# A change to a kernel

A Trainium2 kernel in raw Bass. Each change is traced through the code before it is run; then its result is given, and at the end why.

## The inputs

The reference program's inputs, by name, type and shape:

~~~text
L0_attn_x: float32 [4, 512, 1024]
L0_attn_w_qkv: float32 [1536, 1024]
L0_attn_b_qkv: float32 [1536]
L0_attn_w_o: float32 [1024, 1024]
L0_attn_b_o: float32 [1024]
L0_ffn_gate_w: float32 [8, 1024]
L0_ffn_base_w: float32 [1024, 1024]
L0_ffn_base_b: float32 [1024]
L0_ffn_lora_A: float32 [8, 16, 1024]
L0_ffn_lora_B: float32 [8, 1024, 16]
~~~

## The kernel

This version passes the check below. Parts that the changes do not touch are left out, as marked.

~~~python
from contextlib import ExitStack
import concourse.bass as bass
from concourse import mybir
F32 = mybir.dt.float32
F32R = mybir.dt.float32r
ALU = mybir.AluOpType
ACT = mybir.ActivationFunctionType
AX_X = mybir.AxisListType.X
P = 128
D = 1024
KC = D // P
BATCH, SEQ = 4, 512
NT = BATCH * SEQ // P
TT = SEQ // P
HEADS, KV, HD = 32, 8, 32
REP = HEADS // KV
NG = BATCH * KV
EXP, RANK = 8, 16
ER = EXP * RANK
AGW = EXP + ER
FW = AGW + D
EPS = 1e-5
SCALING = 2.0
INV_SQRT_HD = float(HD) ** -0.5
HALF = 512
MASKED = -1.0e30
# ... lines 27 to 32 stand in the diff
QCOLS = 2 * PAIRS * P
VD = KV * HD
QKV = QCOLS + VD
USES = PAIRS + 2
EVACS = 4 * PAIRS + TT
KROWS = 3 * HD
XRING = 3
SLOTS = 4
PIECE = 384
NPIECE = OUT_SPLIT // PIECE
WO_LOADS = 8
WO_LOAD = OUT_SPLIT // WO_LOADS
# ... lines 45 to 48 left out
SUMS = 4
FIRST = [SCORES.index((kc, kc)) for kc in range(TT)]
FFN_ORDER = (6, 0, 1, 3, 4, 2, 5, 7)
# ... lines 52 to 60 stand in the diff
             "V0 V1 V2 V3 D".split()]
ROW_BANKS = (0, 1, 2, 7)
SHORT = NG - 3
PRIME_AT, PRIME_STEP = 13, 3
EARLY = (("R", 0), ("R", 1), ("T", 0), ("R", 2))
def ring_units():
    step = [(what[0], int(what[1:] or 0)) for what in ORDER if what[0] in "RT"]
    units = [("R", 0, i, i % 2) for i in range(NR)]
    for n in range(-1, NG):
        order = list(EARLY) + [unit for unit in step if unit not in EARLY] if n == 0 else step
        for at, (kind, i) in enumerate(order):
            group = n + 2 if kind == "R" else n + 1
            if group < NG:
                early = n < 0 or n == 0 and at < len(EARLY)
                units.append((kind, group, i, (NR + at) % 2 if early else ROW_BANKS[at % len(ROW_BANKS)]))
# ... lines 76 to 80 left out
    at = [u[:3] for u in RING].index(unit)
# ... lines 82 to 90 left out
def wait(eng, sem, value):
    if value > 0:
        eng.wait_ge(sem, value)
def tile_after(b, p):
    if b == 0:
# ... lines 96 to 103 stand in the diff
    v_scratch = nc.dram_tensor("v_scratch", [NT, P, VD], F32).ap()
    att_scratch = nc.dram_tensor("att_scratch", [BATCH, KV, P, SEQ], F32).ap()
    den_scratch = nc.dram_tensor("den_scratch", [BATCH, KV, REP, SEQ], F32).ap()
    inv_scratch = nc.dram_tensor("inv_scratch", [BATCH, KV, REP, SEQ], F32).ap()
    with ExitStack() as ctx:
        arena_bytes, arena_at = 212800, 16512
        ctx.enter_context(nc.sbuf_tensor("arena", [P, arena_bytes], mybir.dt.uint8))
        start = arena_at + 128
        limit = arena_at + arena_bytes
        def sem(name):
            return ctx.enter_context(nc.semaphore(name))
        class Map:
            def __init__(self, at, size=None):
                self.at = at
                self.end = limit if size is None else at + size
# ... lines 119 to 125 left out
                return t
        m = Map(start)
# ... lines 128 to 133 stand in the diff
        ln_ve = [m(f"ln_ve{j}", [P, 1]) for j in range(LN)]
        ln_mm = [m(f"ln_mm{j}", [P, 1]) for j in range(LN)]
# ... lines 136 to 147 left out
        e_size = XRING * D * 4
# ... lines 149 to 155 left out
        for j, at in enumerate((c_at, d_at)):
# ... lines 157 to 160 left out
        x_first = [m(f"x_first{j}", [P, D]) for j in range(TT)]
        m = Map(e_at, e_size)
        x_ring = [m(f"x_ring{j}", [P, D]) for j in range(XRING)]
# ... lines 164 to 178 left out
        bf_row = m("bf_row", [P, D])
# ... lines 180 to 219 left out
        x1 = [m(f"x1_{j}", [P, D]) for j in range(2)] + [x1_last]
# ... lines 221 to 227 left out
        before = m("before", [P, EXP, EXP])
# ... lines 229 to 240 left out
        bank = [ctx.enter_context(nc.psum_tensor(f"bank{i}", [P, HALF], F32)) for i in range(8)]
# ... lines 242 to 275 left out
        shift_sb = sem("shift_sb")
# ... lines 277 to 297 left out
        res_loaded = [sem(f"res_loaded{j}") for j in range(X1)]
# ... lines 299 to 306 left out
        xt2_ready = sem("xt2_ready")
        ffn_ps = sem("ffn_ps")
# ... lines 309 to 313 left out
        lora_ps = sem("lora_ps")
        z_step = sem("z_step")
        z_scale = sem("z_scale")
        z_norm = sem("z_norm")
        out_stored = sem("out_stored")
# ... lines 319 to 328 left out
        def pairs_stored(eng, last):
            for j in range(2):
                eng.wait_ge(qk_stored[j], 32 * ((last - j) // 2 + 1))
# ... lines 332 to 347 left out
        def _(sp):
            def load_first(t):
                sp.dma_start(x_first[t][:], x[t]).then_inc(first_loaded[t], 16)
            def load_wq(c, j):
                cols = slice(WQ_FIRST * j, WQ_FIRST if j == 0 else QKV)
                sp.dma_start(wq_raw[:, c, cols], w_qkv[:, c, cols]).then_inc(wq_loaded[j][c], 16)
            def load_x(t):
                r = (t - TT) % XRING
                wait(sp, xt_ps, t - XRING + 1 if t >= TT + XRING else 0)
# ... lines 357 to 382 left out
            def load_group(n):
# ... lines 384 to 392 left out
                cols = slice(REP * SEQ * (g % 2), REP * SEQ * (g % 2) + REP * SEQ)
# ... lines 394 to 397 left out
                sp.dma_start(q_dst[0:2 * HD, :], q[:, cols]).then_inc(qk_loaded[s], 16)
                sp.dma_start(q_dst[2 * HD:KROWS, :], q[0:HD, cols]).then_inc(qk_loaded[s], 16)
# ... lines 400 to 410 left out
            def load_shift(n):
                s = n % SLOTS
                sp.wait_ge(shift_sb, n + 1)
                for i, part in enumerate((shift_h, shift_l)):
                    dst = q_t[s][KROWS + i:KROWS + i + 1, :, :].bitcast(F32)
                    sp.dma_start(dst, part[n % 2][:].bitcast(F32)).then_inc(shift_loaded[s], 16)
            def load_out(i):
                cols = slice(WO_LOAD * i, WO_LOAD * (i + 1))
                sp.wait_ge(proj_ps, PROJECTED)
                sp.dma_start(wo_raw[:, cols], w_out[:, cols]).then_inc(wo_loaded[i], 16)
# ... lines 421 to 426 left out
            def load_sums(b):
                sp.wait_ge(den_stored, 16 * KV * (b + 1))
                wait(sp, inv_stored, 16 * b)
# ... lines 430 to 433 left out
            for b in range(BATCH):
                for p in range(PAIRS):
# ... lines 436 to 442 left out
                    if t is not None and t + XRING < NT:
                        load_x(t + XRING)
# ... lines 445 to 450 stand in the diff
            def load_ffn(c):
                sp.dma_start(wf_raw[c][:], w_ffn[:, c, :]).then_inc(wf_loaded[c], 16)
# ... lines 453 to 462 left out
            def load_inverses(t):
# ... lines 464 to 466 left out
                elif t == 1:
                    sp.wait_ge(row_max, NR * NG)
                    sp.wait_ge(score_ps, NS * (NG - 1))
                elif t == 2:
# ... lines 471 to 478 left out
            def load_res(t):
                if t == 0:
                    sp.wait_ge(att_stored[0], 16 * (NG // 2))
                elif t == 1:
                    sp.wait_ge(den_stored, 16 * NG)
                    sp.wait_ge(att_stored[1], 16 * (NG // 2))
                elif t >= X1:
# ... lines 486 to 492 stand in the diff
                if n >= KV and n % KV == 1:
                    load_sums(n // KV - 1)
# ... lines 495 to 504 left out
                if n == WO_LOADS + 3:
                    sp.dma_start(bf_row[:], b_ffn[0].partition_broadcast(P)).then_inc(late_loaded, 16)
# ... lines 507 to 539 left out
            store_att(NG - 1)
            store_den(NG - 1)
            load_res(1)
# ... lines 543 to 551 stand in the diff
                    load_inverses(t + 2)
# ... lines 553 to 559 stand in the diff
        @block.gpsimd
        def _(pool):
            def scale_and_shift(j, count, before_it):
                nc.gpsimd.tensor_tensor(ln_rs[j][:], ln_ve[j][:], minus_half[:], ALU.pow).then_inc(count, 1)
                pool.wait_ge(count, before_it + 1)
                nc.gpsimd.tensor_tensor(ln_nm[j][:], ln_mm[j][:], ln_rs[j][:], ALU.mult).then_inc(count, 1)
# ... lines 566 to 568 left out
            def rope_pair(b, p):
# ... lines 570 to 576 left out
                nc.gpsimd.tensor_tensor(r[:, 1, 0, :], r[:, 1, 0, :], r[:, 1, 1, :], ALU.add).then_inc(rope_sum, 1)
# ... lines 578 to 585 left out
            for b in range(BATCH):
                for p in range(PAIRS):
                    rope_pair(b, p)
                    t = tile_after(b, p)
                    if t is not None and t + 2 < NT:
                        scale1(t + 2)
            def scale_y(t):
                pool.wait_ge(y_step, 13 * t + 7)
                wait(pool, y_norm, 2 * t)
# ... lines 595 to 601 left out
            def add_keys(n, i, total, a, b):
                pool.wait_ge(prob_ready, NS * n + b + 1)
                if i == 0:
                    wait(pool, den_ps, n - 1)
                elif i == 1:
# ... lines 607 to 610 left out
                first = total if a is None else prob[n % 2][:, a, :, :]
                nc.gpsimd.tensor_tensor(total, first, prob[n % 2][:, b, :, :], ALU.add).then_inc(prob_summed, 1)
            def piece_lo(i):
                cols = slice(PIECE * i, PIECE * (i + 1))
                pool.wait_ge(wo_hi, i + 1)
                nc.gpsimd.tensor_tensor(wo_l[:, cols], wo_raw[:, cols], wo_h[:, cols].bitcast(F32), ALU.subtract
# ... lines 617 to 632 left out
                    piece_lo(n - 1)
            def scale_x1(t):
                pool.wait_ge(y_step, 13 * t + 13)
                scale_and_shift(0, y_scale, 4 * t + 2)
            def scale_z(t):
                pool.wait_ge(z_step, 9 * t + 8)
                scale_and_shift(1, z_scale, 2 * t)
            scale_x1(0)
            for t in range(NT + 1):
                if t > 0:
                    scale_z(t - 1)
# ... lines 644 to 647 left out
        def _(act):
            def normalise1(t):
                j = t % LN
                act.wait_ge(ln1_norm, 2 * t + 2)
                nc.scalar.activation(x_in(t)[:], x_in(t)[:], ACT.Identity, bias=ln_nm[j][:], scale=ln_rs[j][:]
                                     ).then_inc(xn_ready, 1)
            def transposed1(t):
                b, tt = t // TT, t % TT
                wait(act, proj_ps, 2 * USES * (b - 1))
                act.wait_ge(xt_ps, t + 1)
                for h in range(2):
                    last = nc.scalar.copy(xt_h[b % 2][:, 4 * h:4 * h + 4, P * tt:P * tt + P],
                                          xt_bank(t, h)[:].rearrange("p (c t) -> p c t", t=P))
                last.then_inc(xt_hi, 1)
            def wq_to_hi(c, j):
                cols = slice(WQ_FIRST * j, WQ_FIRST if j == 0 else QKV)
                act.wait_ge(wq_loaded[j][c], 16)
                nc.scalar.copy(wq_h[:, c, cols], wq_raw[:, c, cols]).then_inc(wq_hi, 1)
# ... lines 666 to 694 left out
            def shift_to_hi(n):
                act.wait_ge(shift_ps, n + 1)
                if n >= 2:
                    act.wait_ge(shift_loaded[(n - 2) % SLOTS], 32 * ((n - 2) // SLOTS + 1))
                nc.scalar.activation(shift_h[n % 2][:], shift_bank(n)[0:REP * TT, 0:P], ACT.Copy, scale=-1.0
                                     ).then_inc(shift_hi, 1)
            for b in range(BATCH):
                for p in range(PAIRS):
# ... lines 703 to 706 left out
                    if b == BATCH - 1 and p == 2:
                        shift_to_hi(0)
            shift_to_hi(1)
            def piece_hi(i):
                cols = slice(PIECE * i, PIECE * (i + 1))
                act.wait_ge(wo_loaded[(PIECE * (i + 1) - 1) // WO_LOAD], 16)
                nc.scalar.copy(wo_h[:, cols], wo_raw[:, cols]).then_inc(wo_hi, 1)
            def exps(n, i):
                if i == 0:
                    if n == 0:
                        act.wait_ge(proj_ps, PROJECTED)
                    wait(act, pv_ps, n - 1)
                    wait(act, den_ps, n - 1)
# ... lines 720 to 724 left out
                nc.scalar.activation(prob[n % 2][:, i, :, :].rearrange("p h q -> p (h q)"),
                                     score_bank(n, i)[:], ACT.Exp, scale=INV_SQRT_HD
                                     ).then_inc(prob_ready, 1)
            def split_att(t):
                act.wait_ge(att_scaled, t + 1)
                wait(act, o_ps, 2 * t)
                nc.scalar.copy(at_h[:], at_raw[:]).then_inc(at_hi, 1)
            def split_ffn(i):
                c = FFN_ORDER[i]
                act.wait_ge(wf_loaded[c], 16)
                nc.scalar.copy(wf_h[c][:], wf_raw[c][:]).then_inc(wf_hi, 1)
            def copy_values(n):
                act.wait_ge(pv_ps, n + 1)
                wait(act, att_stored[n % 2], 16 * (n // 2))
                nc.scalar.copy(att[n % 2][:], bank[6][:]).then_inc(att_ready, 1)
            def copy_sums(n):
                act.wait_ge(den_ps, n + 1)
                wait(act, den_stored, 16 * n)
                nc.scalar.copy(den_sb[:], den_bank(n)[:]).then_inc(den_ready, 1)
            for n in range(NG):
                exps(n, 0)
                exps(n, 1)
                if n == NG - 1:
                    split_ffn(1)
# ... lines 749 to 767 stand in the diff
                    exps(n, i)
                if n == NG - 5:
                    split_ffn(0)
            def normalise_y(t):
                act.wait_ge(y_scale, 4 * t + 2)
                nc.scalar.activation(y[:], y[:], ACT.Identity, bias=ln_nm[0][:], scale=ln_rs[0][:]
                                     ).then_inc(y_norm, 1)
            def normalise_x1(t):
                act.wait_ge(y_scale, 4 * t + 4)
                nc.scalar.activation(y[:], x1[t % X1][:], ACT.Identity, bias=ln_nm[0][:], scale=ln_rs[0][:]
                                     ).then_inc(y_norm, 1)
            def transposed2(t):
                act.wait_ge(xt2_ps, t + 1)
                for h in range(2):
                    nc.scalar.copy(xt2_h[:, 4 * h:4 * h + 4, :].rearrange("p c t -> p (c t)"), bank[2 + h][:]
                                   ).then_inc(xt2_hi, 1)
            def gate(t):
                act.wait_ge(gate_step, 12 * t + 2)
                nc.scalar.activation(gate_e[:], logit[:], ACT.Exp, bias=neg_top[:]).then_inc(gate_exp, 1)
            def low_to_sbuf(t):
                act.wait_ge(low_ps, t + 1)
# ... lines 789 to 807 stand in the diff
            for t in range(NT + 1):
                if t == NT - 1:
                    low_to_sbuf(t - 1)
                if 1 <= t < NT:
                    transposed2(t)
# ... lines 813 to 819 stand in the diff
                    split_att(t + 2)
                if t + 1 < NT:
                    normalise_x1(t + 1)
# ... lines 823 to 825 left out
        def _(dve):
            def statistics(src, j, count, before_it):
# ... lines 828 to 836 stand in the diff
            def stats1(t):
                x_wait(dve, t)
                wait(dve, xn_ready, t - LN + 1)
                statistics(x_in(t), t % LN, ln1_step, 5 * t)
            def lo1(t):
                b, tt = t // TT, t % TT
                dve.wait_ge(xt_hi, t + 1)
                for h in range(2):
                    part = (slice(None), slice(4 * h, 4 * h + 4), slice(P * tt, P * tt + P))
                    last = nc.vector.tensor_tensor(
                        xt_l[b % 2][part], xt_bank(t, h)[:].rearrange("p (c t) -> p c t", t=P),
                        xt_h[b % 2][part].bitcast(F32), ALU.subtract)
                last.then_inc(xt_ready, 1)
            def wq_to_lo(c, j):
                cols = slice(WQ_FIRST * j, WQ_FIRST if j == 0 else QKV)
                dve.wait_ge(wq_hi, KC * j + c + 1)
                nc.vector.tensor_tensor(wq_l[:, c, cols], wq_raw[:, c, cols], wq_h[:, c, cols].bitcast(F32),
                                        ALU.subtract).then_inc(wq_ready, 1)
            def rope_half(b, p, i):
# ... lines 856 to 859 left out
                half = bank[2 + 2 * (u % 3) + i]
                bias = bias_qk[:, 2 * p + i:2 * p + i + 1]
                dve.wait_ge(proj_ps, 2 * u + i + 1)
                for j, factor in enumerate((cos_sb, sin_sb) if i == 0 else (sin_sb, cos_sb)):
                    nc.vector.scalar_tensor_tensor(out=r[:, j, i, :], in0=half[:], scalar=bias, in1=factor[:],
                                                   op0=ALU.add, op1=ALU.mult).then_inc(evac, 1)
            def v_bias(t):
# ... lines 867 to 869 left out
                wait(dve, v_stored[t % 2], 16 * (t // 2))
                nc.vector.tensor_tensor(v_out[t % 2][:], bank[2 + 2 * (u % 3) + tt % 2][:, 0:VD], bias_v[:], ALU.add
                                        ).then_inc(evac, 1)
            def maxima(n, i):
# ... lines 874 to 878 left out
                if i == 0:
                    wait(dve, shift_ps, n - 1)
                for at, h in enumerate(heads):
                    row = row_bank(n, i)[:, w * at:w * at + w]
                    last = nc.vector.tensor_tensor_reduce(
                        out=row, in0=row, in1=row_mask[:, SEQ - w:SEQ], scale=1.0, scalar=LOWEST,
                        op0=ALU.add, op1=ALU.max, accum_out=row_top[n % 2][:, h, qb:qb + 1])
                last.then_inc(row_max, 1)
            def shift_lo(n):
                dve.wait_ge(shift_hi, n + 1)
                nc.vector.scalar_tensor_tensor(out=shift_l[n % 2][:], in0=shift_bank(n)[0:REP * TT, 0:P], scalar=-1.0,
                                               in1=shift_h[n % 2][:].bitcast(F32), op0=ALU.mult, op1=ALU.subtract
                                               ).then_inc(shift_sb, 1)
# ... lines 892 to 913 left out
            for b in range(BATCH - 1):
                for p in range(PAIRS):
# ... lines 916 to 918 left out
                    if t is not None:
# ... lines 920 to 927 left out
            for p in range(PAIRS):
                for i in range(2):
                    for c in range(KC):
                        for kind, n, j in primed_after(p, i, c):
                            if kind == "R":
                                maxima(n, j)
                            if (kind, n, j) == ("R", 1, 3):
                                shift_lo(0)
                    rope_half(b, p, i)
            v_bias(TT * b)
            maxima(2, 0)
            v_bias(TT * b + 1)
# ... lines 940 to 947 left out
            def scale_att(t):
                dve.wait_ge(att_loaded, 16 * (t + 1))
                dve.wait_ge(inv_loaded, 16 * REP * (t + 1))
                nc.vector.tensor_tensor(at_raw[:], at_raw[:], inverses(t)[:], ALU.mult
# ... lines 952 to 955 left out
            def project_bias(t, n):
                if n == 0:
                    wait(dve, xt2_ps, t)
                dve.wait_ge(o_ps, 2 * t + n + 1)
                cols = slice(HALF * n, HALF * n + HALF)
                nc.vector.tensor_tensor(y[:, cols], bank[n][:], bo_row[:, cols], ALU.add).then_inc(y_step, 1)
            def y_statistics(t):
                dve.wait_ge(y_step, 13 * t + 2)
                statistics(y, 0, y_step, 13 * t + 2)
            def residual1(t):
                s, r = 13 * t, t % X1
                dve.wait_ge(res_loaded[r], 16 * (t // X1) + 16)
                dve.wait_ge(y_norm, 2 * t + 1)
# ... lines 969 to 976 stand in the diff
                        xt2_l[:, part, :].rearrange("p c t -> p (c t)"), bank[2 + h][:],
                        xt2_h[:, part, :].rearrange("p c t -> p (c t)").bitcast(F32), ALU.subtract
                        ).then_inc(xt2_ready, 1)
            def gate(t):
# ... lines 981 to 983 left out
                dve.wait_ge(ffn_ps, 3 * t + 1)
                step(nc.vector.tensor_copy(logit[:], bank[4][:, 0:EXP]))
# ... lines 986 to 992 left out
                step(nc.vector.tensor_tensor(equal[:], equal[:], before[:], ALU.mult))
                dve.wait_ge(gate_step, s + 5)
                step(nc.vector.tensor_tensor(later[:], later[:], equal[:], ALU.add))
                dve.wait_ge(gate_step, s + 6)
                step(nc.vector.tensor_reduce(rank[:], later[:], AX_X, ALU.add))
                dve.wait_ge(gate_step, s + 7)
                dve.wait_ge(gate_exp, t + 1)
                step(nc.vector.scalar_tensor_tensor(out=gate_w[:], in0=rank[:], scalar=1.5, in1=gate_e[:],
                                                    op0=ALU.is_lt, op1=ALU.mult))
                dve.wait_ge(gate_step, s + 8)
                step(nc.vector.tensor_reduce(gate_s[:], gate_w[:], AX_X, ALU.add))
# ... lines 1004 to 1006 left out
                step(nc.vector.tensor_scalar(gate_w[:], gate_w[:], gate_r[:], SCALING, ALU.mult, ALU.mult))
                dve.wait_ge(gate_step, s + 11)
                wait(dve, low_ps, t)
                step(nc.vector.tensor_tensor(low[:], bank[4][:, EXP:AGW].rearrange("p (e r) -> p e r", r=RANK),
                                             gate_w[:].unsqueeze(2).broadcast_to([P, EXP, RANK]), ALU.mult))
            def low_lo(t):
# ... lines 1013 to 1041 stand in the diff
                nc.vector.tensor_tensor(wf_l[c][:], wf_raw[c][:], wf_h[c][:].bitcast(F32), ALU.subtract
                                        ).then_inc(wf_ready, 1)
            def sum_last(n):
                wait(dve, den_ps, n - 1)
                dve.wait_ge(prob_ready, NS * n + SCORES.index((1, 3)) + 1)
                p = prob[n % 2]
                nc.vector.tensor_tensor(key_sum[n % 2][:, 1, :, :], p[:, SCORES.index((0, 3)), :, :],
                                        p[:, SCORES.index((1, 3)), :, :], ALU.add).then_inc(last_summed, 1)
            for n in range(NG):
                after = n + 2 < NG
                def maxima_of(*units):
                    if after:
# ... lines 1054 to 1064 stand in the diff
                maxima_of(6, 7, 8)
                if n < NG - 1:
                    sum_last(n)
                if n == NG - 3:
                    scale_att(0)
                maxima_of(9, 10)
# ... lines 1071 to 1088 left out
            lo2(0)
            split_ffn(5)
            split_ffn(6)
            split_ffn(7)
# ... lines 1093 to 1103 stand in the diff
                if 0 < t < NT - 2:
                    scale_att(t + 2)
                if t + 1 < NT:
                    project_bias(t + 1, 1)
                    y_statistics(t + 1)
# ... lines 1109 to 1115 stand in the diff
                if t == 0:
                    dve.wait_ge(y_scale, 4 * (t + 1) + 4)
                if t + 2 < NT:
# ... lines 1119 to 1126 left out
        def _(pe):
# ... lines 1128 to 1132 left out
            def transpose1(t):
# ... lines 1134 to 1136 left out
                for c in range(KC):
                    last = nc.tensor.transpose(xt_bank(t, c // 4)[:, P * (c % 4):P * (c % 4) + P],
                                               x_in(t)[:, P * c:P * c + P], ident[:])
                last.then_inc(xt_ps, 1)
            def project_chunk(b, p, i, c):
                cols = slice(P * (2 * p + i), P * (2 * p + i) + P)
                dst = bank[2 + 2 * ((USES * b + p) % 3) + i]
                return product(dst[:], wq_h[:, c, cols], wq_l[:, c, cols], xt_h[b % 2][:, c, :], xt_l[b % 2][:, c, :],
                               c == 0, c == KC - 1)
            def project_pair(b, p):
# ... lines 1147 to 1149 left out
                wait(pe, evac, evacs(u - 2) if u >= 3 else 0)
                for i in range(2):
                    for c in range(KC):
                        last = project_chunk(b, p, i, c)
                        if c == KC - 1:
                            last.then_inc(proj_ps, 1)
                        if b == BATCH - 1:
                            for kind, n, j in primed_after(p, i, c):
# ... lines 1158 to 1161 left out
            def project_v(b, tt):
# ... lines 1163 to 1166 left out
                for c in range(KC):
                    last = product(bank[2 + 2 * (u % 3) + tt % 2][:, 0:VD], xt_h[b % 2][:, c, rows],
                                   xt_l[b % 2][:, c, rows], wq_h[:, c, QCOLS:QKV], wq_l[:, c, QCOLS:QKV],
                                   c == 0, c == KC - 1)
                last.then_inc(proj_ps, 1)
            def ring_free(kind, n, i):
                before_it = ring_before((kind, n, i))
                if before_it is None:
                    wait(pe, evac, EVACS * BATCH if n >= 2 else 0)
                elif before_it[0] == "R":
                    pe.wait_ge(row_max, NR * before_it[1] + before_it[2] + 1)
                else:
                    pe.wait_ge(shift_sb, before_it[1] + 1)
            def row_scores(n, i):
# ... lines 1181 to 1189 left out
                for at, h in enumerate(heads):
                    last = mm(dst[:, w * at:w * at + w], q_t[s][0:KROWS, h, P * qb:P * qb + P], k_t[s][0:KROWS, 0:w],
                              start=(at == 0), stop=True, skip_group_check=True)
                last.then_inc(row_ps, 1)
# ... lines 1194 to 1198 left out
            def scores(n, i):
# ... lines 1200 to 1206 left out
                wait(pe, prob_ready, NS * n + i - 2)
# ... lines 1208 to 1211 left out
            def weigh(n, kc):
                b, g = n // KV, n % KV
                if kc == 0:
                    wait(pe, den_ready, min(n, NG - 2))
# ... lines 1216 to 1218 left out
                first, last_of = FIRST[kc], FIRST[kc] + TT - kc
                pe.wait_ge(prob_ready, NS * n + last_of)
                pe.wait_ge(prob_masked, TT * n + kc + 1)
                for h in range(REP):
                    last = mm(bank[6][HD * h:HD * h + HD, P * kc:SEQ].rearrange("p (b q) -> p b q", q=P),
                              v_sb[b % 2][:, kc, HD * g:HD * g + HD], prob[n % 2][:, first:last_of, h, :],
                              start=(kc == 0), stop=(kc == TT - 1), skip_group_check=True)
                if kc == TT - 1:
                    last.then_inc(pv_ps, 1)
            def denominators(n):
# ... lines 1229 to 1231 left out
                elif n == NG - 2:
                    pe.wait_ge(row_max, NR * NG)
                    pe.wait_ge(shift_sb, NG)
# ... lines 1235 to 1248 left out
                for h in range(REP):
                    dst = den_bank(n)[HD * h:HD * h + HD, :].rearrange("p (b q) -> p b q", q=P)
                    last = mm(dst[:, 1:2, :], ones[:], p[:, FIRST[1]:FIRST[1] + 1, h, :], start=False, stop=True,
# ... lines 1252 to 1257 left out
                if n in (SHORT, NG - 1):
                    for h in range(REP):
                        dst = den_bank(n)[HD * h:HD * h + HD, :].rearrange("p (b q) -> p b q", q=P)
                        last = mm(dst[:, 3:4, :], ones[:], p[:, FIRST[3]:FIRST[3] + 1, h, :], start=False, stop=True,
                                  skip_group_check=True)
                last.then_inc(den_ps, 1)
# ... lines 1264 to 1266 left out
            def half_chunk(c, half):
                cols = slice(SEQ // 2 * half, SEQ // 2 * half + SEQ // 2)
# ... lines 1269 to 1291 left out
            for c in range(HALVES, KC):
                pe.wait_ge(wq_ready, c + 1)
                for p in range(2):
                    for i in range(2):
                        last = project_chunk(0, p, i, c)
                        if c == KC - 1:
                            last.then_inc(proj_ps, 1)
# ... lines 1299 to 1325 left out
            def project_out_chunk(t, n, c):
                cols = slice(D * c + HALF * n, D * c + HALF * n + HALF)
                last = product(bank[n][:], at_h[:, c, :], at_l[:, c, :], wo_h[:, cols], wo_l[:, cols], c == 0,
                               c == KC - 1)
                if c == KC - 1:
                    last.then_inc(o_ps, 1)
            def project_out(t, n):
                if n == 0:
                    pe.wait_ge(at_ready, t + 1)
                wait(pe, y_step, 13 * (t - 1) + n + 1)
                for c in range(KC):
                    project_out_chunk(t, n, c)
            def project_first(n, c):
# ... lines 1339 to 1345 stand in the diff
                kind, i = what[0], int(what[1:] or 0)
                if n == 0 and (what in ("S0", "S1") or (kind, i) in EARLY):
                    return
                if kind == "S" and n < NG:
                    scores(n, i)
                if kind == "R" and n + 2 < NG:
                    row_scores(n + 2, i)
                if kind == "T" and n + 1 < NG:
                    shift_transpose(n + 1)
                if kind == "V" and n > 0:
                    weigh(n - 1, i)
                if kind == "D" and n > 0:
                    denominators(n - 1)
                if kind == "O":
                    project_first(n - (NG - 2), i)
            for n in range(NG + 1):
                for what in (ORDER if n < NG - 2 else ORDER_OUT[n - NG + 2]):
                    step2(n, what)
            def transpose2(t):
                pe.wait_ge(y_norm, 2 * t + 2)
                wait(pe, xt2_ready, 2 * t)
                for c in range(KC):
# ... lines 1368 to 1385 stand in the diff
                nc.tensor.transpose(bank[7][:, 0:P], low[:].rearrange("p e r -> p (e r)"), ident[:]).then_inc(low_ps, 1)
# ... lines 1387 to 1393 stand in the diff
                                   False, True)
                    last.then_inc(lora_ps, 1)
# ... lines 1396 to 1398 left out
            for t in range(NT):
# ... lines 1400 to 1410 left out
                    project_out(t + 1, 1)
                if t < NT - 1:
# ... lines 1413 to 1420 stand in the diff
    import numpy as np
    import concourse.bacc as bacc
    from concourse import mybir as mb
    from concourse.bass_utils import run_bass_kernel_spmd
    order = []
    for p in range(PAIRS):
        for i in range(2):
            heads = [8 * p + h for h in range(8)]
            order.append(np.array([h * HD + 2 * d + i for d in range(HD // 2) for h in heads]))
    order = np.concatenate(order)
# ... lines 1431 to 1434 left out
    w_qkv = by_partition(arr["L0_attn_w_qkv"][np.concatenate([order, v_order])].T)
    w_o = by_partition(arr["L0_attn_w_o"].T).reshape(P, KC * D)
    lora_b = arr["L0_ffn_lora_B"].transpose(0, 2, 1).reshape(ER, D)
    w_ffn = np.concatenate([arr["L0_ffn_gate_w"].T, arr["L0_ffn_lora_A"].reshape(ER, D).T, arr["L0_ffn_base_w"].T], 1)
# ... lines 1439 to 1441 left out
    def table(t):
        return np.ascontiguousarray(np.repeat(t.T, P // (HD // 2), axis=0))
    causal = np.where(np.tril(np.ones((P, P), bool)), 0.0, MASKED).astype(np.float32)
    inputs = {
        "x": np.ascontiguousarray(arr["L0_attn_x"].reshape(NT, P, D)),
        "w_qkv": w_qkv,
        "b_qk": np.ascontiguousarray(arr["L0_attn_b_qkv"][order].reshape(2 * PAIRS, P).T),
# ... lines 1449 to 1460 left out
    aps = [nc.dram_tensor(k, v.shape, mb.dt.from_np(v.dtype), kind="ExternalInput").ap() for k, v in inputs.items()]
# ... lines 1462 to 1465 left out
~~~

## The check

Each version is built for the chip and then run in the instruction-level simulator with its race detector on. The run must end, and the outputs must be finite and agree with the reference within bounds. A version can fail by a data race, a semaphore race, a deadlock, NaN or inf, wrong values, a read of memory that it has not written, or a refusal by the build. The simulator fills memory that was never written with NaN and refuses most reads of bytes that still belong to an earlier tile.

## Change 1, to the kernel above

~~~diff
--- before.py
+++ after.py
@@ -27,6 +27,8 @@
 LOWEST = -3.0e38
 OUT_SPLIT = (KC + 1) * D
 FFN_COLS = [(0, AGW + 256), (AGW + 256, 384), (AGW + 640, 384)]
+LAST_COLS = [(0, AGW + 256), (AGW + 256, 512), (AGW + 768, 256)]
+LAST_STATS = [(0, 512), (512, 256), (768, 256)]
 PAIRS = 5
 WQ_FIRST = 4 * P
 HALVES = 4
@@ -52,9 +54,9 @@
 SPILL = 256
 X1 = 3
 LN = 3
-ORDER = ("S0 R0 R1 S1 S2 V0 V1 V2 V3 R2 T R3 R4 "
+ORDER = ("S0 R0 R1 S1 S2 V0 V1 T V2 V3 R2 R3 R4 "
          "S3 S4 S5 R5 D S6 R6 R7 S7 R8 S8 S9 R9 R10").split()
-ORDER_OUT = [("S0 S1 S2 V0 V1 V2 V3 S3 S4 S5 D T S6 S7 O0 S8 O1 S9 O2 "
+ORDER_OUT = [("S0 S1 S2 V0 V1 V2 V3 S3 S4 S5 T D S6 S7 O0 S8 O1 S9 O2 "
               "O3 O4 O5 O6 O7").split(),
              ("S0 O0 S1 O1 S2 O2 S3 O3 V0 V1 V2 V3 S4 O4 S5 O5 S6 O6 S7 O7 "
               "S8 S9 D").split(),
@@ -96,8 +98,8 @@
         return TT + p - 1 if p > 0 else None
     t = TT * (b + 1) + p
     return t if p < TT and t < NT else None
-def final_cols(t):
-    return [slice(0, HALF), slice(HALF, D)] if t == NT - 1 else [slice(0, D)]
+def ffn_cols(t):
+    return LAST_COLS if t == NT - 1 else FFN_COLS
 def build(nc, x, w_qkv, b_qk, b_v, w_out, b_o, w_ffn, b_ffn, cos_t, sin_t, ident_h, row_mask_h, before_h, out):
     q_scratch = nc.dram_tensor("q_scratch", [BATCH, PAIRS - 1, 2, 2, P, SEQ], F32).ap()
     k_scratch = nc.dram_tensor("k_scratch", [BATCH, 2, 2, P, SEQ], F32).ap()
@@ -128,6 +130,7 @@
         ident = m("ident", [P, P])
         ones = m("ones", [P, HD])
         ln_st = [m(f"ln_st{j}", [P, 2, 6]) for j in range(LN)]
+        ln_last = m("ln_last", [P, len(LAST_STATS), 6])
         ln_mv = [m(f"ln_mv{j}", [P, 2]) for j in range(LN)]
         ln_rs = [m(f"ln_rs{j}", [P, 1]) for j in range(LN)]
         ln_nm = [m(f"ln_nm{j}", [P, 1]) for j in range(LN)]
@@ -445,6 +448,8 @@
                     if b == BATCH - 1 and p == 3:
                         load_shift(0)
                 for t in range(TT * b, TT * b + TT):
+                    if t == NT - 2:
+                        load_shift(1)
                     store_v(t)
             load_v(0)
             load_out(0)
@@ -486,7 +491,7 @@
                     sp.wait_ge(z_step, 9 * (t - X1) + 9)
                 sp.dma_start(x1[t % X1][:], x[t]).then_inc(res_loaded[t % X1], 16)
             for n in range(NG):
-                if n + 1 < NG:
+                if 0 < n < NG - 1:
                     load_shift(n + 1)
                 if 1 <= n < WO_LOADS:
                     load_out(n)
@@ -543,9 +548,13 @@
             load_res(2)
             load_sums(BATCH - 1)
             def store_out(t):
-                for i, cols in enumerate(final_cols(t)):
-                    sp.wait_ge(z_step, 9 * t + 9 + i)
-                    sp.dma_start(out[t][:, cols], z[:, cols]).then_inc(out_stored, 16)
+                sp.wait_ge(z_step, 9 * t + 9)
+                sp.dma_start(out[t], z[:]).then_inc(out_stored, 16)
+            def store_last(t):
+                sp.wait_ge(z_step, 9 * t + 11)
+                sp.dma_start(out[t][:, HALF:D], z[:, HALF:D]).then_inc(out_stored, 16)
+                sp.wait_ge(z_norm, t + 2)
+                sp.dma_start(out[t][:, 0:HALF], z[:, 0:HALF]).then_inc(out_stored, 16)
             for t in range(NT + 1):
                 if 0 < t < NT - 2:
                     load_att(t + 2)
@@ -553,7 +562,10 @@
                 if t == 2:
                     store_inverses(BATCH - 1)
                 if t > 0:
-                    store_out(t - 1)
+                    if t < NT:
+                        store_out(t - 1)
+                    else:
+                        store_last(t - 1)
                     if t + 2 < NT:
                         load_res(t + 2)
             sp.wait_ge(out_stored, 16 * (NT + 1))
@@ -749,19 +761,19 @@
                 exps(n, 2)
                 if n == NG - 2:
                     split_att(0)
+                if 0 < n < NG - 2:
+                    shift_to_hi(n + 1)
                 if 0 < n < NG - 1:
                     copy_values(n - 1)
-                if 0 < n < NG - 2:
-                    shift_to_hi(n + 1)
                 exps(n, 3)
                 exps(n, 4)
                 if 1 <= n <= NPIECE:
                     piece_hi(n - 1)
                 exps(n, 5)
+                if n == NG - 2:
+                    shift_to_hi(n + 1)
                 if 0 < n < NG - 1:
                     copy_sums(n - 1)
-                    if n == NG - 2:
-                        shift_to_hi(n + 1)
                 elif n > 0:
                     copy_values(n - 1)
                 for i in range(6, NS):
@@ -789,19 +801,23 @@
                 nc.scalar.copy(low_h[:], bank[7][:, 0:P]).then_inc(low_hi, 1)
             def normalise_z(t):
                 act.wait_ge(z_scale, 2 * t + 2)
-                for cols in final_cols(t):
-                    nc.scalar.activation(z[:, cols], z[:, cols], ACT.Identity, bias=ln_nm[1][:],
-                                         scale=ln_rs[1][:]).then_inc(z_norm, 1)
+                nc.scalar.activation(z[:], z[:], ACT.Identity, bias=ln_nm[1][:], scale=ln_rs[1][:]).then_inc(z_norm, 1)
+            def normalise_last(t):
+                act.wait_ge(z_scale, 2 * t + 2)
+                nc.scalar.activation(z[:, HALF:D], z[:, HALF:D], ACT.Identity, bias=ln_nm[1][:], scale=ln_rs[1][:]
+                                     ).then_inc(z_norm, 1)
+                act.wait_ge(z_step, 9 * t + 10)
+                nc.scalar.activation(z[:, 0:HALF], z[:, 0:HALF], ACT.Identity, bias=ln_nm[1][:]).then_inc(z_norm, 1)
             split_att(1)
             split_ffn(2)
             copy_sums(NG - 2)
             normalise_y(0)
             copy_values(NG - 1)
             split_ffn(3)
+            normalise_x1(0)
             split_ffn(4)
-            normalise_x1(0)
+            transposed2(0)
             copy_sums(NG - 1)
-            transposed2(0)
             split_ffn(5)
             split_ffn(6)
             split_ffn(7)
@@ -813,7 +829,10 @@
                 if t > 0:
                     if t != NT - 1:
                         low_to_sbuf(t - 1)
-                    normalise_z(t - 1)
+                    if t < NT:
+                        normalise_z(t - 1)
+                    else:
+                        normalise_last(t - 1)
                 if t + 1 < NT:
                     normalise_y(t + 1)
                 if t + 2 < NT:
@@ -828,9 +847,9 @@
                 for h in range(2):
                     nc.vector.bn_stats(ln_st[j][:, h, :], src[:, HALF * h:HALF * h + HALF]).then_inc(count, 1)
                 moments(j, count, before_it)
-            def moments(j, count, before_it):
+            def moments(j, count, before_it, parts=None):
                 dve.wait_ge(count, before_it + 2)
-                nc.vector.bn_aggr(ln_mv[j][:], ln_st[j][:]).then_inc(count, 1)
+                nc.vector.bn_aggr(ln_mv[j][:], ln_st[j][:] if parts is None else parts).then_inc(count, 1)
                 dve.wait_ge(count, before_it + 3)
                 nc.vector.tensor_scalar(ln_ve[j][:], ln_mv[j][:, 1:2], EPS, None, ALU.add).then_inc(count, 1)
                 nc.vector.tensor_scalar(ln_mm[j][:], ln_mv[j][:, 0:1], -1.0, None, ALU.mult).then_inc(count, 1)
@@ -969,8 +988,8 @@
                 nc.vector.tensor_tensor(x1[r][:], y[:], x1[r][:], ALU.add).then_inc(y_step, 1)
                 dve.wait_ge(y_step, s + 8)
                 statistics(x1[r], 0, y_step, s + 8)
-            def lo2(t):
-                for h in range(2):
+            def lo2(t, halves=(0, 1)):
+                for h in halves:
                     dve.wait_ge(xt2_hi, 2 * t + h + 1)
                     part = slice(4 * h, 4 * h + 4)
                     nc.vector.tensor_tensor(
@@ -1013,29 +1032,46 @@
                 dve.wait_ge(low_hi, t + 1)
                 nc.vector.tensor_tensor(low_l[:], bank[7][:, 0:P], low_h[:].bitcast(F32), ALU.subtract
                                         ).then_inc(low_ready, 1)
-            def ffn_sum(t):
+            def ffn_add(t, b):
+                if b == 0:
+                    wait(dve, out_stored, 16 * t)
+                at, w = ffn_cols(t)[b]
+                lo = max(at, AGW)
+                dve.wait_ge(lora_ps, 3 * t + b + 1)
+                cols = slice(lo - AGW, at + w - AGW)
+                nc.vector.tensor_tensor(z[:, cols], bank[4 + b][:, lo - at:w], bf_row[:, cols], ALU.add
+                                        ).then_inc(z_step, 1)
+            def ffn_sum(t, first=0):
+                for b in range(first, 3):
+                    ffn_add(t, b)
+                dve.wait_ge(z_step, 9 * t + 3)
+                statistics(z, 1, z_step, 9 * t + 3)
+            def last_part(i):
+                at, w = LAST_STATS[i]
+                nc.vector.bn_stats(ln_last[:, i, :], z[:, at:at + w]).then_inc(z_step, 1)
+            def last_sum(t):
                 s = 9 * t
-                wait(dve, out_stored, 16 * t)
-                for b, (at, w) in enumerate(FFN_COLS):
-                    lo = max(at, AGW)
-                    if t == NT - 1 and b == 2:
-                        dve.wait_ge(z_step, s + 2)
-                        nc.vector.bn_stats(ln_st[1][:, 0, :], z[:, 0:HALF]).then_inc(z_step, 1)
-                    dve.wait_ge(lora_ps, 3 * t + b + 1)
-                    cols = slice(lo - AGW, at + w - AGW)
-                    nc.vector.tensor_tensor(z[:, cols], bank[4 + b][:, lo - at:w], bf_row[:, cols], ALU.add
-                                            ).then_inc(z_step, 1)
-                if t == NT - 1:
-                    dve.wait_ge(z_step, s + 4)
-                    nc.vector.bn_stats(ln_st[1][:, 1, :], z[:, HALF:D]).then_inc(z_step, 1)
-                    moments(1, z_step, s + 3)
-                else:
-                    dve.wait_ge(z_step, s + 3)
-                    statistics(z, 1, z_step, s + 3)
+                ffn_add(t, 0)
+                ffn_add(t, 1)
+                dve.wait_ge(z_step, s + 2)
+                last_part(0)
+                last_part(1)
+                ffn_add(t, 2)
+                dve.wait_ge(z_step, s + 5)
+                last_part(2)
+                moments(1, z_step, s + 4, ln_last[:])
             def residual2(t):
-                for i, cols in enumerate(final_cols(t)):
-                    dve.wait_ge(z_norm, t + 1 + i)
-                    nc.vector.tensor_tensor(z[:, cols], z[:, cols], x1[t % X1][:, cols], ALU.add).then_inc(z_step, 1)
+                dve.wait_ge(z_norm, t + 1)
+                nc.vector.tensor_tensor(z[:], z[:], x1[t % X1][:], ALU.add).then_inc(z_step, 1)
+            def last_residual(t):
+                dve.wait_ge(z_scale, 2 * t + 1)
+                low_half, high_half = slice(0, HALF), slice(HALF, D)
+                nc.vector.scalar_tensor_tensor(out=z[:, low_half], in0=z[:, low_half], scalar=ln_rs[1][:],
+                                               in1=x1[t % X1][:, low_half], op0=ALU.mult, op1=ALU.add
+                                               ).then_inc(z_step, 1)
+                dve.wait_ge(z_norm, t + 1)
+                nc.vector.tensor_tensor(z[:, high_half], z[:, high_half], x1[t % X1][:, high_half], ALU.add
+                                        ).then_inc(z_step, 1)
             def split_ffn(i):
                 c = FFN_ORDER[i]
                 dve.wait_ge(wf_hi, i + 1)
@@ -1054,11 +1090,13 @@
                         for i in units:
                             maxima(n + 2, i)
                 if n > 0:
-                    maxima_of(0, 1, 2)
+                    maxima_of(0, 1)
                 if n == NG - 2:
                     split_att(0)
                 if 0 < n < NG - 1:
                     shift_lo(n + 1)
+                if n > 0:
+                    maxima_of(2)
                 maxima_of(3, 4, 5)
                 if n >= KV and n % KV == 4:
                     invert_sums(n // KV - 1)
@@ -1093,11 +1131,17 @@
             for t in range(NT + 1):
                 if t == NT - 1:
                     low_lo(t - 1)
-                if 1 <= t < NT:
+                    lo2(t, (0,))
+                    ffn_add(t - 1, 0)
+                    lo2(t, (1,))
+                    ffn_sum(t - 1, 1)
+                elif t == NT:
+                    low_lo(t - 1)
+                    last_sum(t - 1)
+                    last_residual(t - 1)
+                elif t > 0:
                     lo2(t)
-                if t > 0:
-                    if t != NT - 1:
-                        low_lo(t - 1)
+                    low_lo(t - 1)
                     ffn_sum(t - 1)
                 if t > 0 and t + 1 < NT:
                     project_bias(t + 1, 0)
@@ -1109,7 +1153,7 @@
                 if t == 0:
                     dve.wait_ge(y_scale, 4 * (t + 1) + 2)
                     scale_att(2)
-                if t > 0:
+                if 0 < t < NT:
                     residual2(t - 1)
                 if t + 1 < NT:
                     residual1(t + 1)
@@ -1339,7 +1383,6 @@
                 if n == 0 and c == 0:
                     pe.wait_ge(at_ready, 1)
                     pe.wait_ge(row_max, NR * NG)
-                    pe.wait_ge(shift_sb, NG)
                     pe.wait_ge(wo_ready, NPIECE)
                 project_out_chunk(0, n, c)
             def step2(n, what):
@@ -1368,18 +1411,24 @@
                     last = nc.tensor.transpose(bank[2 + c // 4][:, P * (c % 4):P * (c % 4) + P],
                                                y[:, P * c:P * c + P], ident[:])
                 last.then_inc(xt2_ps, 1)
-            def ffn(t, blocks=range(3)):
+            def ffn(t, blocks=range(3), chunks=range(KC)):
+                order = range(KC) if t == NT - 1 else FFN_ORDER
                 for b in blocks:
-                    at, w = FFN_COLS[b]
-                    wait(pe, z_step, 9 * (t - 1) + b + 1)
-                    for i, c in enumerate(FFN_ORDER):
-                        if b == 0 and i == 0:
+                    at, w = ffn_cols(t)[b]
+                    if 0 in chunks:
+                        wait(pe, z_step, 9 * (t - 1) + b + 1)
+                    for i in chunks:
+                        c = order[i]
+                        if b == 0 and t == NT - 1 and i % (KC // 2) == 0:
+                            pe.wait_ge(xt2_ready, 2 * t + 1 + i // (KC // 2))
+                        elif b == 0 and i == 0:
                             pe.wait_ge(xt2_ready, 2 * t + 2)
                         if t == 0 and b == 0:
                             pe.wait_ge(wf_ready, i + 1)
                         last = product(bank[4 + b][:, 0:w], xt2_h[:, c, :], xt2_l[:, c, :], wf_h[c][:, at:at + w],
                                        wf_l[c][:, at:at + w], i == 0, False)
-                    last.then_inc(ffn_ps, 1)
+                    if KC - 1 in chunks:
+                        last.then_inc(ffn_ps, 1)
             def transpose_low(t):
                 pe.wait_ge(gate_step, 12 * t + 12)
                 wait(pe, low_ready, t)
@@ -1387,7 +1436,7 @@
             def lora(t, blocks=range(3)):
                 pe.wait_ge(low_ready, t + 1)
                 for b in blocks:
-                    at, w = FFN_COLS[b]
+                    at, w = ffn_cols(t)[b]
                     lo = max(at, AGW)
                     cols = slice(KC * D + lo - AGW, KC * D + at + w - AGW)
                     last = product(bank[4 + b][:, lo - at:w], low_h[:], low_l[:], wo_h[:, cols], wo_l[:, cols],
@@ -1413,8 +1462,9 @@
                     ffn(t)
             ffn(NT - 1, (0, 1))
             transpose_low(NT - 1)
+            ffn(NT - 1, (2,), range(0, 3))
             lora(NT - 1, (0, 1))
-            ffn(NT - 1, (2,))
+            ffn(NT - 1, (2,), range(3, KC))
             lora(NT - 1, (2,))
 def kernel(L0_attn_x, L0_attn_w_qkv, L0_attn_b_qkv, L0_attn_w_o, L0_attn_b_o, L0_ffn_gate_w, L0_ffn_base_w,
            L0_ffn_base_b, L0_ffn_lora_A, L0_ffn_lora_B):
~~~

### Trace

1. The hunks, in order.
- Constants: LAST_COLS, LAST_STATS; T moves to index 2 of the ring order; T precedes D in ORDER_OUT[0]; `ffn_cols`.
- SBUF: `ln_last`, 3*6*4 = 72 bytes per partition.
- SP: `load_shift(1)` goes before `store_v(NT - 2)`; the loop now covers 0 < n < NG-1; `store_last` waits on `z_step` and `z_norm`.
- ACT: `shift_to_hi` earlier; the prologue reordered; `normalise_last`.
- DVE: `moments` takes parts; `lo2` by halves; `ffn_add`, `ffn_sum`, `last_sum`, `last_residual` on `z`, `z_step`, banks 4 to 6; `shift_lo` between maxima 1 and 2.
- PE: a `shift_sb` wait removed from `project_first`; `ffn` by chunks with split `xt2_ready` waits.
- Pool: no hunk.

2. Ring order. The step list is now R0 R1 T R2 R3 ... R10, twelve units, and agrees with EARLY. With ROW_BANKS (0, 1, 2, 7) T falls on bank 2 and R2 on bank 7. The unit before T in bank 2 is index 10 of the preceding step, R9. `ring_free` waits `row_max` for it, and DVE reaches it in the preceding iteration. DVE now runs maxima 0, 1, `shift_lo`, 2, the same order as the units. ACT's `shift_to_hi(n+1)` needs T, issued before V2; `copy_values(n-1)` needs V3, issued later. No cycle shows here.

3. The removed `pe.wait_ge(shift_sb, NG)` before O0. Does `project_first(0, c)` write a bank that T still holds? It writes bank[0]; T of group NG-1 sits at index 2, bank 2. The R units in bank 0 are covered by the kept `pe.wait_ge(row_max, NR * NG)`. `denominators(NG-2)` keeps its own `shift_sb` wait. Closed for bank 0; the other den_bank lines are left out.

4. `load_shift(1)` in SP before `store_v(NT-2)`. It waits `shift_sb` >= 2. Could DVE be stuck behind it? `v_bias(NT-2)` and `v_bias(NT-1)` wait for the stores of tiles NT-4 and NT-3 (`v_stored[t % 2]`, 16*(t//2)), both issued before `load_shift(1)`. The place of `shift_lo(1)` in DVE is in left-out lines. In the loop, n = 1 gives `load_shift(2)` and n = 30 gives `load_shift(31)`, so 0 to 31 are each loaded once.

5. PE widths. Last tile: AGW = 8 + 128 = 136; block 0 is 392 columns, block 1 is 512, block 2 is 256, all at most 512 fp32, one bank each. The end is 136+768+256 = 1160 = FW. Split waits: i = 0 waits `xt2_ready` 2t+1 and i = 4 waits 2t+2; with order `range(KC)` chunks 0-3 are half 0. The two halves of `lo2` increment in that order. `ffn(NT-1, (2,), range(0,3))` contains 0, so it takes the bank-6 wait; the second part starts at i = 3 with start false and carries the `ffn_ps` increment. Sound.

6. DVE at t = NT-1: `low_lo(14)`, `lo2(15,(0,))`, `ffn_add(14,0)`, `lo2(15,(1,))`, `ffn_sum(14,1)`. PE's `ffn(15)` block 0 waits `z_step` 9*14+1 = 127, given by `ffn_add(14,0)`, which needs `lora(14)`. The count for tile 14 remains 3 adds, 2 bn_stats, aggr, ve, mm, residual = 9. Consistent.

7. The count of `z_step` for t = 15, s = 135. `ffn_add` 0 gives s+1, `ffn_add` 1 gives s+2, `last_part(0)` s+3, `last_part(1)` s+4, `ffn_add` 2 s+5, `last_part(2)` s+6. `moments(1, z_step, s + 4, ...)` waits s+6, aggr gives s+7, waits s+7; `ln_ve` gives s+8; `ln_mm` gives s+9. `last_residual` then gives s+10 and s+11. Consumers: `normalise_last` waits 9t+10 and `store_last` 9t+11, which agree with these.

8. The remaining consumer is Pool: `pool.wait_ge(z_step, 9 * t + 8)` followed by `scale_and_shift(1, z_scale, 2 * t)`. Was 8 right before? The old last tile had add, add, bn_stats, add, bn_stats = 5, aggr 6, ve 7, mm 8: yes. Now a third bn_stats makes the eighth increment that of `ln_ve`, and `ln_mm` comes ninth. At t = 15 Pool passes at 143, while `ln_mm[1]` is written by the instruction that raises it to 144.

9. Does anything else order the read? Pool's first instruction reads `ln_ve[1]`, ordered by 143. Then `pool.wait_ge(count, before_it + 1)` is on `z_scale`, Pool's own increment, which says nothing about DVE. Next, `nc.gpsimd.tensor_tensor(ln_nm[j][:], ln_mm[j][:], ln_rs[j][:], ALU.mult)` reads `ln_mm[1]`. The two `tensor_scalar` instructions are adjacent on DVE, with separate increments; completion of the first does not order the second. The Trainium skill's architecture page says engines run in parallel and synchronize only through semaphores. So the write of `ln_mm[1]` and its read on Pool are unordered. In time the write very likely lands first, since Pool's `pow` lies between, but no edge says so. `scale_z` is printed whole, so no left-out wait stands inside it, and the `scale_z(t - 1)` call at t = NT is printed too.

10. Rest of the tail. `last_residual` waits `z_scale` 2t+1, which covers `ln_rs[1]`; its SBUF operands are legal for DVE. The low half of `z` then takes the ACT bias after s+10, and the high half is normalised at `z_norm` t+1, added, and stored after s+11. `store_last` waits t+2 for the low half. `out_stored` totals NT+1 = 17 transfers, as waited. `ln_last` is fully written (parts 0, 1, 2) before aggr at s+6. `last_part(0)` reads columns 0:512 after s+2, covering 0:256 and 256:768.

11. Weighing. No deadlock is visible in the printed lines, and values would probably come out right. The unordered access to `ln_mm[1]` exists on every schedule and the race detector looks for exactly that: the Pool wait 9*t+8 is one short of the last tile's ninth increment. The forecast is a data race.

Verdict before the run: it fails with a data race (chance of passing: 5 in 100).

### Result

The version deadlocked.

~~~text
DeadlockException: Deadlock detected!
simulate(): machine quiescent with 66 timeline(s) still parked — deadlock:
  core 0 I-1300: parked on SemWait { wait: SyncWait { sync_type: semaphore, id: 138, ant_name: Some("evac"), wait_mode: sem_ge_imm, wait_value: Some(87), wait_reg: None }, receive_overhead_ns: 35 }
[cut]
~~~

## Trying a fix

The cut message shows `evac` stuck below 87. `EVACS` is 24, so 87 = 72 + 3*4 + 3: the third evacuation of pair 3, last batch, in `rope_half(b, 3, 1)`. For n = -1 `ring_units` takes banks `(NR + at) % 2`. Moving T to index 2 puts T(0) in bank 1, and R(1,3), at = 4, takes that bank next. `ring_free` holds R(1,3) until `shift_sb` is 1, but DVE runs `maxima(1, 3)` before `shift_lo(0)`. Formerly T(0) had bank 0, followed there by R4. A repair must put `shift_lo(0)` after R(1,2), the unit behind T; moving T back would undo the change. The same slip of an old position against a new order is Pool's `9 * t + 8`, the race of steps 8 and 9.

~~~diff
--- before.py
+++ after.py
@@ -648,5 +648,5 @@
                 scale_and_shift(0, y_scale, 4 * t + 2)
             def scale_z(t):
-                pool.wait_ge(z_step, 9 * t + 8)
+                pool.wait_ge(z_step, 9 * t + 8 + (t == NT - 1))
                 scale_and_shift(1, z_scale, 2 * t)
             scale_x1(0)
@@ -951,5 +951,5 @@
                             if kind == "R":
                                 maxima(n, j)
-                            if (kind, n, j) == ("R", 1, 3):
+                            if (kind, n, j) == ("R", 1, 2):
                                 shift_lo(0)
                     rope_half(b, p, i)
~~~

R(1,2) sits in bank 0 behind R(1,1), so its maxima do not need `shift_sb`; T(0) is issued before it, and ACT already takes `shift_to_hi(0)` at pair 2. R(1,3) can then enter bank 1. Pool waits for the ninth `z_step` increment only at the last tile, before `last_residual` needs Pool. The main risk is another bank or order conflict in left-out lines, around `den_bank` or `shift_lo(1)`, that the early deadlock hid. Chance of passing: 77 in 100.

The patched version passed the check.

The run confirms that both hunks together pass; the patched version was not run on a chip. The second hunk, in DVE, cures the cycle. That `maxima` waits for the scores of its unit, and where `primed_after` places the units, stand in left-out lines. No run tested the first hunk, in Pool, alone; it cures a race read from the code and gives up the overlap of Pool's `pow` with the write of `ln_mm[1]` at the last tile. "A repair must put `shift_lo(0)` after R(1,2)" is too strong: `shift_lo(0)` has to come before `maxima(1, 3)`, and by the printed lines a place directly after `maxima(1, 1)` would also serve, since T(0) waits in bank 1 only for the maxima of R(1,0).

## Why change 1 failed

The deciding rule is in the code: `ring_free` lets PE reuse T's bank only after `shift_sb`, so `shift_lo` has to precede the maxima of the next unit there. Before, R3 lay between. A chip would hang too: the Trainium skill's debugging page lists unsatisfiable semaphore waits as a cause. For `ln_mm[1]`, a count has to include the write read; five steps before `moments`, not six, made 8 enough.

The trace in hindsight. Step 2 went wrong. It took the moved T through the steady ring and closed with "No cycle shows here", assuming that the priming pass, n = -1, behaved alike. That pass uses two banks, and DVE's place for `shift_lo(0)` there is tied to a literal unit that the diff leaves alone.

Numbering n = -1 by `(NR + at) % 2` would have shown it. Step 4 looked only at `shift_lo(1)`, and step 11's "No deadlock is visible" falls with step 2.

The race of steps 8 and 9 is supported by the code, but no run showed it: the deadlock comes in the last projection batch, before any `z_step`. The patched version does not have it, since Pool waits for one more increment when `t == NT - 1`.

To carry over. When a unit moves within a ring order, recompute its bank and its successor in that bank for the priming pass too, and check that each consumer trigger tied to a literal unit still fires before the successor's wait.
